# MoE token accumulation: output tensor used as first accumulator, padding rows masked by index bounds, final combine by accumulating DMA

A Trainium2 kernel in raw Bass, reviewed for correctness before it was run.

## The reference

~~~python
import numpy as np
import jax
import jax.numpy as jnp
def _softmax(x, axis=-1):
    return jax.nn.softmax(x, axis=axis)
def _gelu(x):
    return jax.nn.gelu(x, approximate=True)
def _silu(x):
    return jax.nn.silu(x)
def _sigmoid(x):
    return jax.nn.sigmoid(x)
def _layernorm(x, axis=-1, eps=1e-05):
    m = jnp.mean(x, axis=axis, keepdims=True)
    v = jnp.var(x, axis=axis, keepdims=True)
    return (x - m) / jnp.sqrt(v + eps)
def _scatter_add(tgt, idx, src, axis=0):
    return tgt.at[idx].add(src)
def _segment_sum(src, seg, n):
    return jax.ops.segment_sum(src, seg, n)
kernel_name = 'mk_adaln_ffn_d1_seqx_r4_41c87e'
def setup_inputs(seed: int=0):
    np.random.seed(seed)
    _w = jnp.asarray
    def _rec_inputs():
        import jax
        import jax.numpy as jnp
        _rk = jax.random.key(seed)
        x = 7.22e-05 + 1 * jax.random.normal(jax.random.fold_in(_rk, 1), (8, 512, 256), jnp.float32)
        _lenS = 512 - jax.random.randint(jax.random.fold_in(_rk, 7), (8,), 0, max(1, 512 // 4) + 1, jnp.int32)
        _lenS2 = 512 - jax.random.randint(jax.random.fold_in(_rk, 8), (8,), 0, max(1, 512 // 4) + 1, jnp.int32)
        itok_BxS_0_999 = jax.random.randint(jax.random.fold_in(_rk, 11), (8, 512), 0, 250, jnp.int32)
        itok_BxS_0_4 = jax.random.randint(jax.random.fold_in(_rk, 12), (8, 512), 0, 5, jnp.int32)
        cond_512 = 0.00199304 + 1.00034 * jax.random.normal(jax.random.fold_in(_rk, 14), (8, 128), jnp.float32)
        cond_64 = 0.0990542 + 1.04422 * jax.random.normal(jax.random.fold_in(_rk, 15), (8, 64), jnp.float32)
        fside_Bx32_0 = -0.136436 + 0.990155 * jax.random.normal(jax.random.fold_in(_rk, 16), (8, 32), jnp.float32)
        _validS = jnp.arange(512)[None, :] < _lenS[:, None]
        _validS2 = jnp.arange(512)[None, :] < _lenS2[:, None]
        _causal = jnp.tril(jnp.ones((512, 512), dtype=bool))
        mask_BxS_ik0 = jnp.where(jnp.broadcast_to(_validS[:, :], (8, 512)), 0, 1).astype(jnp.int32)
        return (x, itok_BxS_0_999, itok_BxS_0_4, cond_512, cond_64, fside_Bx32_0, mask_BxS_ik0)
    x, itok_BxS_0_999, itok_BxS_0_4, cond_512, cond_64, fside_Bx32_0, mask_BxS_ik0 = _rec_inputs()
    def _L0_cond_setup():
        import jax, jax.numpy as jnp
        import numpy as np
        EPS = 1e-05
        def _ln(x, g, b):
            m = jnp.mean(x, axis=-1, keepdims=True)
            v = jnp.mean((x - m) ** 2, axis=-1, keepdims=True)
            return (x - m) * jax.lax.rsqrt(v + EPS) * g + b
        def _mlp_ln(s, W1, b1, W2, b2, g, b):
            h = jax.nn.silu(s @ W1 + b1) @ W2 + b2
            return _ln(h, g, b)
        key = jax.random.key(seed)
        B, S, D = (4, 512, 256)
        MEM, NOI, RES = (128, 64, 32)
        ks = jax.random.split(key, 40)
        ki = iter(range(40))
        def nrm(shape, scale=0.02):
            return jax.random.normal(ks[next(ki)], shape, jnp.float32) * scale
        def gamma(shape):
            return jnp.ones(shape, jnp.float32) + nrm(shape)
        inp = {'x': jax.random.normal(ks[next(ki)], (B, S, D), jnp.float32), 'pathway_ids': jax.random.randint(ks[next(ki)], (B, S), 0, 250), 'compartment_ids': jax.random.randint(ks[next(ki)], (B, S), 0, 5), 'time_steps': jax.random.randint(ks[next(ki)], (B, S), 0, 5), 'scale_type': jax.random.randint(ks[next(ki)], (B, S), 0, 3), 'memory_state': jax.random.normal(ks[next(ki)], (B, MEM), jnp.float32), 'noise_state': jax.random.normal(ks[next(ki)], (B, NOI), jnp.float32), 'resource_state': jax.random.normal(ks[next(ki)], (B, RES), jnp.float32), 'pw_g': gamma((250, D)), 'pw_b': nrm((250, D)), 'cp_g': gamma((5, D)), 'cp_b': nrm((5, D)), 'tm_g': gamma((5, D)), 'tm_b': nrm((5, D)), 'ms_g': gamma((3, D)), 'ms_b': nrm((3, D)), 'mem_W1': nrm((MEM, D)), 'mem_b1': jnp.zeros((D,)), 'mem_W2': nrm((D, D)), 'mem_b2': jnp.zeros((D,)), 'mem_g': gamma((D,)), 'mem_be': jnp.zeros((D,)), 'noi_W1': nrm((NOI, D)), 'noi_b1': jnp.zeros((D,)), 'noi_W2': nrm((D, D)), 'noi_b2': jnp.zeros((D,)), 'noi_g': gamma((D,)), 'noi_be': jnp.zeros((D,)), 'res_W1': nrm((RES, D)), 'res_b1': jnp.zeros((D,)), 'res_W2': nrm((D, D)), 'res_b2': jnp.zeros((D,)), 'res_g': gamma((D,)), 'res_be': jnp.zeros((D,)), 'int_W1': nrm((6 * D, D)), 'int_b1': jnp.zeros((D,)), 'int_W2': nrm((D, D)), 'int_b2': jnp.zeros((D,)), 'int_g': gamma((D,)), 'int_be': jnp.zeros((D,)), 'aw': jnp.ones((6,), jnp.float32) / 6.0}
        return inp
    _L0_cond_all = _L0_cond_setup()
    _L0_cond_in = {k: v for k, v in _L0_cond_all.items() if k in ('pw_g', 'pw_b', 'cp_g', 'cp_b', 'tm_g', 'tm_b', 'ms_g', 'ms_b', 'mem_W1', 'mem_b1', 'mem_W2', 'mem_b2', 'mem_g', 'mem_be', 'noi_W1', 'noi_b1', 'noi_W2', 'noi_b2', 'noi_g', 'noi_be', 'res_W1', 'res_b1', 'res_W2', 'res_b2', 'res_g', 'res_be', 'int_W1', 'int_b1', 'int_W2', 'int_b2', 'int_g', 'int_be', 'aw')}
    del _L0_cond_all
    def _L0_ffn_setup():
        import jax, jax.numpy as jnp
        import numpy as np
        DIM = 256
        HID = 128
        N_EXPERTS = 16
        TOP_K = 4
        key = jax.random.key(seed)
        ks = jax.random.split(key, 8)
        s = 0.02
        x = jax.random.normal(ks[0], (2, 256, DIM), dtype=jnp.float32)
        gate_w = jax.random.normal(ks[1], (N_EXPERTS, DIM), dtype=jnp.float32) * s
        w1 = jax.random.normal(ks[2], (N_EXPERTS, HID, DIM), dtype=jnp.float32) * s
        w3 = jax.random.normal(ks[3], (N_EXPERTS, HID, DIM), dtype=jnp.float32) * s
        w2 = jax.random.normal(ks[4], (N_EXPERTS, DIM, HID), dtype=jnp.float32) * s
        sw1 = jax.random.normal(ks[5], (HID, DIM), dtype=jnp.float32) * s
        sw3 = jax.random.normal(ks[6], (HID, DIM), dtype=jnp.float32) * s
        sw2 = jax.random.normal(ks[7], (DIM, HID), dtype=jnp.float32) * s
        return {'x': x, 'gate_w': gate_w, 'w1': w1, 'w3': w3, 'w2': w2, 'sw1': sw1, 'sw3': sw3, 'sw2': sw2}
    _L0_ffn_all = _L0_ffn_setup()
    _L0_ffn_in = {k: v for k, v in _L0_ffn_all.items() if k in ('gate_w', 'w1', 'w3', 'w2', 'sw1', 'sw3', 'sw2')}
    del _L0_ffn_all
    return {'x': x, 'itok_BxS_0_999': itok_BxS_0_999, 'itok_BxS_0_4': itok_BxS_0_4, 'cond_512': cond_512, 'cond_64': cond_64, 'fside_Bx32_0': fside_Bx32_0, 'mask_BxS_ik0': mask_BxS_ik0, 'L0_cond_pw_g': _L0_cond_in['pw_g'], 'L0_cond_pw_b': _L0_cond_in['pw_b'], 'L0_cond_cp_g': _L0_cond_in['cp_g'], 'L0_cond_cp_b': _L0_cond_in['cp_b'], 'L0_cond_tm_g': _L0_cond_in['tm_g'], 'L0_cond_tm_b': _L0_cond_in['tm_b'], 'L0_cond_ms_g': _L0_cond_in['ms_g'], 'L0_cond_ms_b': _L0_cond_in['ms_b'], 'L0_cond_mem_W1': _L0_cond_in['mem_W1'], 'L0_cond_mem_b1': _L0_cond_in['mem_b1'], 'L0_cond_mem_W2': _L0_cond_in['mem_W2'], 'L0_cond_mem_b2': _L0_cond_in['mem_b2'], 'L0_cond_mem_g': _L0_cond_in['mem_g'], 'L0_cond_mem_be': _L0_cond_in['mem_be'], 'L0_cond_noi_W1': _L0_cond_in['noi_W1'], 'L0_cond_noi_b1': _L0_cond_in['noi_b1'], 'L0_cond_noi_W2': _L0_cond_in['noi_W2'], 'L0_cond_noi_b2': _L0_cond_in['noi_b2'], 'L0_cond_noi_g': _L0_cond_in['noi_g'], 'L0_cond_noi_be': _L0_cond_in['noi_be'], 'L0_cond_res_W1': _L0_cond_in['res_W1'], 'L0_cond_res_b1': _L0_cond_in['res_b1'], 'L0_cond_res_W2': _L0_cond_in['res_W2'], 'L0_cond_res_b2': _L0_cond_in['res_b2'], 'L0_cond_res_g': _L0_cond_in['res_g'], 'L0_cond_res_be': _L0_cond_in['res_be'], 'L0_cond_int_W1': _L0_cond_in['int_W1'], 'L0_cond_int_b1': _L0_cond_in['int_b1'], 'L0_cond_int_W2': _L0_cond_in['int_W2'], 'L0_cond_int_b2': _L0_cond_in['int_b2'], 'L0_cond_int_g': _L0_cond_in['int_g'], 'L0_cond_int_be': _L0_cond_in['int_be'], 'L0_cond_aw': _L0_cond_in['aw'], 'L0_ffn_gate_w': _L0_ffn_in['gate_w'], 'L0_ffn_w1': _L0_ffn_in['w1'], 'L0_ffn_w3': _L0_ffn_in['w3'], 'L0_ffn_w2': _L0_ffn_in['w2'], 'L0_ffn_sw1': _L0_ffn_in['sw1'], 'L0_ffn_sw3': _L0_ffn_in['sw3'], 'L0_ffn_sw2': _L0_ffn_in['sw2']}
def reference(x, itok_BxS_0_999, itok_BxS_0_4, cond_512, cond_64, fside_Bx32_0, mask_BxS_ik0, L0_cond_pw_g, L0_cond_pw_b, L0_cond_cp_g, L0_cond_cp_b, L0_cond_tm_g, L0_cond_tm_b, L0_cond_ms_g, L0_cond_ms_b, L0_cond_mem_W1, L0_cond_mem_b1, L0_cond_mem_W2, L0_cond_mem_b2, L0_cond_mem_g, L0_cond_mem_be, L0_cond_noi_W1, L0_cond_noi_b1, L0_cond_noi_W2, L0_cond_noi_b2, L0_cond_noi_g, L0_cond_noi_be, L0_cond_res_W1, L0_cond_res_b1, L0_cond_res_W2, L0_cond_res_b2, L0_cond_res_g, L0_cond_res_be, L0_cond_int_W1, L0_cond_int_b1, L0_cond_int_W2, L0_cond_int_b2, L0_cond_int_g, L0_cond_int_be, L0_cond_aw, L0_ffn_gate_w, L0_ffn_w1, L0_ffn_w3, L0_ffn_w2, L0_ffn_sw1, L0_ffn_sw3, L0_ffn_sw2):
    import jax
    import jax.numpy as jnp
    def _L0_cond_ref(x, pathway_ids, compartment_ids, time_steps, scale_type, memory_state, noise_state, resource_state, pw_g, pw_b, cp_g, cp_b, tm_g, tm_b, ms_g, ms_b, mem_W1, mem_b1, mem_W2, mem_b2, mem_g, mem_be, noi_W1, noi_b1, noi_W2, noi_b2, noi_g, noi_be, res_W1, res_b1, res_W2, res_b2, res_g, res_be, int_W1, int_b1, int_W2, int_b2, int_g, int_be, aw):
        import jax, jax.numpy as jnp
        import numpy as np
        EPS = 1e-05
        def _ln(x, g, b):
            m = jnp.mean(x, axis=-1, keepdims=True)
            v = jnp.mean((x - m) ** 2, axis=-1, keepdims=True)
            return (x - m) * jax.lax.rsqrt(v + EPS) * g + b
        def _mlp_ln(s, W1, b1, W2, b2, g, b):
            h = jax.nn.silu(s @ W1 + b1) @ W2 + b2
            return _ln(h, g, b)
        h = _ln(x, pw_g[pathway_ids], pw_b[pathway_ids])
        h = _ln(h, cp_g[compartment_ids], cp_b[compartment_ids])
        t = _ln(x, tm_g[time_steps], tm_b[time_steps])
        m = x + _mlp_ln(memory_state, mem_W1, mem_b1, mem_W2, mem_b2, mem_g, mem_be)[:, None, :]
        n = x + _mlp_ln(noise_state, noi_W1, noi_b1, noi_W2, noi_b2, noi_g, noi_be)[:, None, :]
        r = x + _mlp_ln(resource_state, res_W1, res_b1, res_W2, res_b2, res_g, res_be)[:, None, :]
        s = _ln(x, ms_g[scale_type], ms_b[scale_type])
        w = jax.nn.softmax(aw)
        cat = jnp.concatenate([w[0] * h, w[1] * t, w[2] * m, w[3] * n, w[4] * r, w[5] * s], axis=-1)
        return _mlp_ln(cat, int_W1, int_b1, int_W2, int_b2, int_g, int_be)
    def _L0_ffn_ref(x, gate_w, w1, w3, w2, sw1, sw3, sw2):
        import jax, jax.numpy as jnp
        import numpy as np
        DIM = 256
        HID = 128
        N_EXPERTS = 16
        TOP_K = 4
        bsz, seq_len, dim = x.shape
        xf = x.reshape(-1, dim)
        T = xf.shape[0]
        probs = jax.nn.softmax(xf @ gate_w.T, axis=-1)
        top_w, top_idx = jax.lax.top_k(probs, TOP_K)
        top_w = top_w / jnp.sum(top_w, axis=-1, keepdims=True)
        rows = jnp.arange(T)[:, None]
        combine = jnp.zeros((T, N_EXPERTS), dtype=xf.dtype).at[rows, top_idx].set(top_w)
        h1 = jnp.einsum('td,ehd->teh', xf, w1)
        h3 = jnp.einsum('td,ehd->teh', xf, w3)
        act = jax.nn.silu(h1) * h3
        eout = jnp.einsum('teh,edh->ted', act, w2)
        moe_out = jnp.einsum('ted,te->td', eout, combine)
        shared = jax.nn.silu(xf @ sw1.T) * (xf @ sw3.T) @ sw2.T
        return (moe_out + shared).reshape(bsz, seq_len, dim)
    x = x + _L0_ffn_ref(_L0_cond_ref(x, itok_BxS_0_999, itok_BxS_0_4, itok_BxS_0_4, mask_BxS_ik0, cond_512, cond_64, fside_Bx32_0, L0_cond_pw_g, L0_cond_pw_b, L0_cond_cp_g, L0_cond_cp_b, L0_cond_tm_g, L0_cond_tm_b, L0_cond_ms_g, L0_cond_ms_b, L0_cond_mem_W1, L0_cond_mem_b1, L0_cond_mem_W2, L0_cond_mem_b2, L0_cond_mem_g, L0_cond_mem_be, L0_cond_noi_W1, L0_cond_noi_b1, L0_cond_noi_W2, L0_cond_noi_b2, L0_cond_noi_g, L0_cond_noi_be, L0_cond_res_W1, L0_cond_res_b1, L0_cond_res_W2, L0_cond_res_b2, L0_cond_res_g, L0_cond_res_be, L0_cond_int_W1, L0_cond_int_b1, L0_cond_int_W2, L0_cond_int_b2, L0_cond_int_g, L0_cond_int_be, L0_cond_aw), L0_ffn_gate_w, L0_ffn_w1, L0_ffn_w3, L0_ffn_w2, L0_ffn_sw1, L0_ffn_sw3, L0_ffn_sw2)
    return x
_drawn_inputs = setup_inputs
def setup_inputs(seed=0):
    import zlib
    import numpy as np
    out = dict(_drawn_inputs(seed))
    spreads = {'L0_cond_mem_b1': (0.0, 0.8),
     'L0_cond_mem_b2': (0.0, 0.8),
     'L0_cond_mem_be': (0.0, 0.8),
     'L0_cond_noi_b1': (0.0, 0.8),
     'L0_cond_noi_b2': (0.0, 0.8),
     'L0_cond_noi_be': (0.0, 0.8),
     'L0_cond_res_b1': (0.0, 0.8),
     'L0_cond_res_b2': (0.0, 0.8),
     'L0_cond_res_be': (0.0, 0.8),
     'L0_cond_int_b1': (0.0, 0.8),
     'L0_cond_int_b2': (0.0, 0.441),
     'L0_cond_int_be': (0.0, 0.8),
     'L0_cond_aw': (0.1666666716337204, 0.6)}
    factors = {'cond_512': 8.0,
     'cond_64': 8.0,
     'fside_Bx32_0': 8.0,
     'L0_cond_pw_g': 8.0,
     'L0_cond_pw_b': 8.0,
     'L0_cond_cp_g': 8.0,
     'L0_cond_cp_b': 8.0,
     'L0_cond_tm_g': 8.0,
     'L0_cond_tm_b': 8.0,
     'L0_cond_ms_g': 8.0,
     'L0_cond_ms_b': 8.0,
     'L0_cond_mem_W1': 8.0,
     'L0_cond_mem_W2': 8.0,
     'L0_cond_mem_g': 8.0,
     'L0_cond_noi_W1': 8.0,
     'L0_cond_noi_W2': 8.0,
     'L0_cond_noi_g': 8.0,
     'L0_cond_res_W1': 8.0,
     'L0_cond_res_W2': 8.0,
     'L0_cond_res_g': 8.0,
     'L0_cond_int_W1': 8.0,
     'L0_cond_int_W2': 8.0,
     'L0_cond_int_g': 8.0,
     'L0_ffn_gate_w': 8.0,
     'L0_ffn_w1': 8.0,
     'L0_ffn_w3': 8.0,
     'L0_ffn_w2': 8.0,
     'L0_ffn_sw1': 3.748,
     'L0_ffn_sw3': 4.774,
     'L0_ffn_sw2': 4.657}
    for name, (base, spread) in spreads.items():
        noise = np.random.default_rng([zlib.crc32(name.encode()), seed]).standard_normal(out[name].shape)
        drawn = base * np.exp(spread * noise) if base else spread * noise
        out[name] = jnp.asarray(drawn.astype(out[name].dtype))
    for name, factor in factors.items():
        out[name] = (out[name] * factor).astype(out[name].dtype)
    return out
~~~

## The kernel before

This version passed the check below.

Parts that the change does not touch are left out, as marked.

~~~python
from contextlib import ExitStack
import numpy as np
import concourse.bass as bass
from concourse import mybir
F32 = mybir.dt.float32
F32R = mybir.dt.float32r
BF16 = mybir.dt.bfloat16
I32 = mybir.dt.int32
ALU = mybir.AluOpType
ACT = mybir.ActivationFunctionType
AX = mybir.AxisListType
P = 128
NB, S, D = 8, 512, 256
T = NB * S
TJ = S // P
KT = D // P
NE, TOPK, HID = 16, 4, 128
EPS = 1e-5
BT = 2
BROWS = BT * P
CAP = T + BROWS
ROW = 280
COL_W, COL_TOK = D, D + NE
NACC = 2
NBLK = 80
assert P >= NBLK >= T * TOPK // BROWS + NE - 1 and NBLK % NACC == 0
BIG = 3.0e38
SEL = 64
NC, NM = 5, 3
EW = KT * 2 * HID + D
NLATE = 6
C_ID, C_UP, C_CAP, C_SEL, C_TOK, C_END = 0, 128, 256, 272, 273, 277
def wait_past(eng, sem, value):
    if not isinstance(value, int) or value > 0:
        eng.wait_ge(sem, value)
class Shared:
    pass
def build(nc, x, pw_ids, sel_ids, pw_tab, consts, aw, int_w1, int_w2, int_b1, norm_bc,
          tabs, tab_b, gate, mlp_in, mlp_w1, mlp_w2, mlp_b2, mlp_cols, experts, out):
    xlist = nc.dram_tensor("xlist", [NE * CAP + BROWS, ROW], F32, kind="Internal").ap()
    accs = [nc.dram_tensor(f"acc{a}", [T + BROWS, D], F32, kind="Internal").ap() for a in range(NACC)]
    x_b = x.rearrange("(b j p) d -> p b j d", j=TJ, p=P)
    out_b = out.rearrange("(b j p) d -> p b j d", j=TJ, p=P)
    acc_b = [a[0:T, :].rearrange("(b j p) d -> p b j d", j=TJ, p=P) for a in accs]
    acc_r = [a[0:T, :].rearrange("(b r) d -> b r d", b=NB) for a in accs]
    x_r = x.rearrange("(b r) d -> b r d", b=NB)
    with ExitStack() as whole:
        sems = {}
        def sem(name):
            sems[name] = whole.enter_context(nc.semaphore(name))
            return sems[name]
        def psum(name, shape):
            return whole.enter_context(nc.psum_tensor(name, shape, F32))
        def sb(name, shape, dt=F32):
            return whole.enter_context(nc.sbuf_tensor(name, shape, dt))
        wff_at = -(-nc.sbuf_base // 32) * 32
        wff = sb("wff", [P, NE, 2, EW], F32R)
        cst = sb("cst", [P, C_END])
        base = sb("base", [P, NE])
        table = sb("table", [1, 2 * NBLK], I32)
        ident = cst[:, C_ID:C_ID + P]
        banks = [psum(f"bank{i}", [P, 512]) for i in range(8)]
        late = wff[:, NE - NLATE:NE, :, :].rearrange("p e h c -> p (e h c)")
        xs = late[:, 0:2 * 8 * S].rearrange("p (h k s) -> p h k s", h=2, k=8)
        g = Shared()
        g.x_flat = x
        g.x_b, g.x_r, g.out_b, g.out_flat, g.acc_b, g.acc_r = x_b, x_r, out_b, out, acc_b, acc_r
        g.accs, g.xlist, g.pw_ids, g.sel_ids, g.pw_tab, g.consts = accs, xlist, pw_ids, sel_ids, pw_tab, consts
        g.aw, g.int_w1, g.int_w2, g.int_b1, g.norm_bc, g.tabs = aw, int_w1, int_w2, int_b1, norm_bc, tabs
        g.tab_b, g.gate, g.mlp_in, g.mlp_w1, g.mlp_w2, g.mlp_b2 = tab_b, gate, mlp_in, mlp_w1, mlp_w2, mlp_b2
        g.mlp_cols, g.experts, g.wff, g.cst, g.base = mlp_cols, experts, wff, cst, base
        g.ident, g.banks, g.xs, g.wff_at, g.table = ident, banks, xs, wff_at, table
        tokens_block(nc, g, sem)
        experts_block(nc, g, sem)
        sum_block(nc, g, sem)
def tokens_block(nc, g, sem):
    wff, cst, base, ident, xs = g.wff, g.cst, g.base, g.ident, g.xs
    T0, T1, G0, G1, H0, H1, Y0, Y1 = g.banks
    tb, gb, hb, yb = [T0, T1], [G0, G1], [H0, H1], [Y0, Y1]
    with ExitStack() as ctx:
        def sb(name, shape, dt=F32):
            return ctx.enter_context(nc.sbuf_tensor(name, shape, dt))
        wsh = sb("wsh", [P, 2, EW], F32R)
        wint = sb("wint", [P, 2, 8, D], F32R)
        wout = sb("wout", [P, 2, KT, D], F32R)
        wgate = sb("wgate", [P, 2, KT, NE], F32R)
        tab = sb("tab", [SEL, 4, D], F32R)
        btab = sb("btab", [SEL, D], F32R)
        ones = sb("ones", [SEL, P], F32R)
        ones_bf = sb("ones_bf", [P, P], BF16)
# ... lines 91 to 184 left out
        s_h, s_ss, s_sa, s_ahi, s_alo = sem("shared_h"), sem("shared_silu"), sem("shared_act"), sem("shared_hi"), sem("shared_lo")
        s_ys, s_ysh, s_acc, s_st = sem("shared_y"), sem("shared_out"), sem("sums_begun"), sem("shared_stored")
        s_k, s_pk, s_ak, s_ek = sem("dve_setup"), sem("pool_setup"), sem("act_setup"), sem("pe_setup")
        s_go = sem("wait_held")
# ... lines 189 to 196 left out
        LATE = NE - NLATE
        front_mem = [gt[:].rearrange("p j c -> p (j c)"), hhT[:].rearrange("p k s -> p (k s)"),
                     prod[:].rearrange("p q s -> p (q s)")]
        late_stage = [front_mem[0][:, 0:EW], front_mem[0][:, EW:2 * EW], front_mem[1][:, 0:EW], front_mem[2][:, 0:EW]]
        assert len(late_stage) == NLATE - 2
        SETUP_EXPERTS = 1
        NCHUNK = NE + 1
        def pads(eng, of):
            eng.wait_ge(s_route, R_PADROW)
            for e in of:
                r = eng.value_load(padrow[0:1, e:e + 1], min_val=e * CAP, max_val=e * CAP + T)
                eng.dma_start(g.xlist[bass.ds(r, BROWS), :].rearrange("(p t) c -> p t c", t=BT), padtile).then_inc(s_pads, 16)
        def batches(eng, step):
            for n in (0, 1):
# ... lines 211 to 214 left out
            for n in (NB - 2, NB - 1):
                step(n, n % 2, True, n < NB - 1, False)
        block = ctx.enter_context(nc.Block())
        @block.sync
        def _(sp):
            def load_front(n):
# ... lines 221 to 232 left out
            def start_sums(n):
                sp.dma_start(g.acc_r[1][bass.ds(n, 1), :, :], g.x_r[bass.ds(n, 1), :, :]).then_inc(s_acc, 16)
            def store_shared(n):
                held_wait(sp, s_ysh, KT * (n + 1))
                sp.dma_start(g.acc_b[0][:, bass.ds(n, 1), :, :].rearrange("p o j d -> p (o j) d"), ysh[:]).then_inc(s_st, 16)
            load_pid(0, 0)
            load_front(0)
            sp.dma_start(cst[:], g.consts).then_inc(s_c1, 16)
            sp.dma_start(awt, g.aw).then_inc(s_c1, 16)
            sp.dma_start(rawtab[:], g.tabs).then_inc(s_c1, 16)
            sp.dma_start(m_in, g.mlp_in).then_inc(s_c3, 16)
            sp.dma_start(m_cols, g.mlp_cols).then_inc(s_c3, 16)
            sp.dma_start(m_w1[:], g.mlp_w1).then_inc(s_c3, 16)
            sp.dma_start(m_w2[:], g.mlp_w2).then_inc(s_c3, 16)
            sp.dma_start(m_b2[:], g.mlp_b2).then_inc(s_c3, 16)
            sp.dma_start(raw[:], g.int_w1).then_inc(s_c2, 16)
            sp.dma_start(rawtb[:], g.tab_b).then_inc(s_c4, 16)
            sp.dma_start(b1, g.int_b1).then_inc(s_c4, 16)
            sp.dma_start(nbc[:], g.norm_bc).then_inc(s_c5, 16)
            sp.dma_start(rawg[:], g.gate).then_inc(s_c5, 16)
            sp.dma_start(rawo[:], g.int_w2).then_inc(s_c5, 16)
            load_pid(1, 1)
            load_front(1)
            for c in (0, 1):
                load_chunk(c, (c - 1) % NCHUNK, c % 2)
            for c in range(2, SETUP_EXPERTS + 1):
                load_chunk(c, c - 1, c % 2)
            for a in range(NACC):
                sp.dma_start(g.accs[a][T:T + BROWS, :], g.x_flat[0:BROWS, :]).then_inc(s_acc, 16)
            def step(n, par, prev, front, ahead):
                start_sums(n)
                c = n + SETUP_EXPERTS + 1
                if front:
                    load_chunk(c, c - 1, (par + SETUP_EXPERTS + 1) % 2)
                if ahead:
                    load_front(n + 2)
                    load_pid(n + 2, par)
                if prev:
                    store_shared(n - 1)
            batches(sp, step)
            for e in range(SETUP_EXPERTS + NB - 1, LATE):
                load_chunk(e + 1, e, (e + 1) % 2)
            sp.wait_ge(s_hhT, KT * NB)
            sp.wait_ge(s_plo, 6 * NB)
            for e, dst in enumerate(late_stage, LATE + 2):
                sp.dma_start(dst, g.experts[e, :, :]).then_inc(s_late, 16)
            for e in (LATE, LATE + 1):
                load_chunk(e + 1, e, (e + 1) % 2)
            pads(sp, range(0, NE // 2))
            sp.wait_ge(s_route, R_PAD)
            sp.dma_start(g.xlist[NE * CAP:NE * CAP + BROWS, :].rearrange("(p t) c -> p t c", t=BT), padtile).then_inc(s_pads, 16)
            store_shared(NB - 1)
            sp.wait_ge(s_acc, 16 * (NACC + NB))
            sp.wait_ge(s_st, 16 * (NB + 1))
            sp.wait_ge(s_pads, 16 * (NE + 1))
        @block.gpsimd
        def _(pool):
            pool.memset(neghalf[:], -0.5).then_inc(s_pk, 1)
            pool.memset(ones_bf[:], 1.0).then_inc(s_pk, 1)
            def rstd(rs, ve, s_ve, s_rs, n):
                pool.wait_ge(s_ve, n + 1)
                pool.tensor_tensor(rs[:], ve[:], neghalf[:, 0:TJ], ALU.pow).then_inc(s_rs, 1)
            def gathers(n, par):
                pool.wait_ge(s_pid[par], 8 * (n - par) + 16)
                wait_past(pool, s_hhT, KT * n)
                held(pool)
                for j in range(TJ):
                    pool.indirect_dma_start(gt[:, j, :], None, g.pw_tab,
                                            bass.IndirectOffsetOnAxis(ap=pid[:, par, j:j + 1], axis=0)).then_inc(s_gt, 16)
            def shift(n):
                pool.wait_ge(s_u1, n + 1)
                pool.tensor_tensor(gt[:, :, 0:D], gt[:, :, 0:D], gt[:, :, D:2 * D], ALU.add).then_inc(s_u2, 1)
            def scatter(n, par, first, last):
                if first == 0:
                    pool.wait_ge(s_pay, n + 1)
                    pool.wait_ge(s_idx, n + 1)
                    held(pool)
                for q in range(first, last):
                    j, k = q // TOPK, q % TOPK
                    pool.indirect_dma_start(g.xlist, bass.IndirectOffsetOnAxis(ap=idx[par][:, j, k:k + 1], axis=0),
                                            pay[par][:, j, :], None).then_inc(s_sc[par], 16)
            gathers(0, 0)
            pool.wait_ge(s_pk, 2)
            rstd(rs1, ve1, s_ve1, s_rs1, 0)
            shift(0)
            rstd(rs2, ve2, s_ve2, s_rs2, 0)
            pool.wait_ge(s_k, K_MVE)
            pool.tensor_tensor(tmp[0:96, 1:2], tmp[0:96, 0:1], neghalf[0:96, 0:1], ALU.pow).then_inc(s_pk, 1)
            rstd(rs1, ve1, s_ve1, s_rs1, 1)
            gathers(1, 1)
            def step(n, par, prev, front, ahead):
# ... lines 324 to 335 left out
                if prev:
                    scatter(n - 1, 1 - par, 11, 16)
            batches(pool, step)
            scatter(NB - 1, 1, 0, 16)
            for p in (0, 1):
                pool.wait_ge(s_sc[p], 16 * TOPK * TJ * (NB // 2))
        @block.scalar
        def _(act):
            def x_hi(n, h):
# ... lines 345 to 499 left out
            pads(act, range(NE // 2, NE))
        @block.tensor
        def _(pe):
            def three(out, l, r, start=True, stop=True):
                pe.matmul(out, l(0), r(0), start=start, stop=False)
                pe.matmul(out, l(0), r(1), start=False, stop=False)
                return pe.matmul(out, l(1), r(0), start=False, stop=stop)
            def turn(h, src):
                for j in range(TJ):
# ... lines 509 to 539 left out
            def hidden(n, h, ks=(0, 1, 4, 5, 6, 7, 2, 3)):
                pe.wait_ge(s_xlo, KT * (n + 1))
                pe.wait_ge(s_plo, 6 * n + 4)
                if h == 0 and ks[0] == 0:
                    wait_past(pe, s_ysh, 2 * (n - 1))
                    for i in (0, 1):
                        mm = pe.matmul(hb[i][:], btab[:, i * P:(i + 1) * P], oh[:], start=True, stop=False)
                    mm.then_inc(s_ohu, 1)
                for k in ks:
                    if h == 0 and k == 2:
                        pe.wait_ge(s_plo, 6 * (n + 1))
                    mm = three(hb[h][:], lambda w: wint[:, w, k, h * P:(h + 1) * P], lambda w: xs[:, w, k, :],
                               start=False, stop=(k == 3))
                if ks[-1] == 3:
                    mm.then_inc(s_hid, 1)
            def second(n):
# ... lines 556 to 558 left out
                for j in range(TJ):
                    o = yb[j // 2][:, (j % 2) * D:(j % 2 + 1) * D]
                    for k in range(KT):
                        three(o, lambda w: ssp[:, w, k, j * P:(j + 1) * P], lambda w: wout[:, w, k, :],
                              start=(k == 0), stop=False)
                    pe.matmul(o, ones[:], tab[:, 3, :], start=False, stop=True).then_inc(s_y2, 1)
            def logits(n):
                pe.wait_ge(s_chi, KT * (n + 1))
# ... lines 567 to 584 left out
            def ranks(n):
                pe.wait_ge(s_top, TOPS * n + 6)
                pe.matmul(Y1[:, 0:TJ * NE], upper[:], mask[:].rearrange("p j e -> p (j e)"), start=True, stop=False,
                          skip_group_check=True)
                for d in range(1, TJ):
                    pe.matmul(Y1[:, d * NE:TJ * NE], ones_bf[:], mask[:, 0:TJ - d, :].rearrange("p j e -> p (j e)"),
                              start=False, stop=(d == TJ - 1), skip_group_check=True)
                for j in range(TJ):
                    mm = pe.matmul(Y1[:, TJ * NE:(TJ + 1) * NE], ones_bf[:], mask[:, j, :], start=(j == 0),
# ... lines 594 to 623 left out
            for q, (t, w) in enumerate(((0, 0), (1, 1), (2, 5))):
                for k in range(KT):
                    mm = pe.matmul(Y0[0:SEL, 0:D], rawtb[:, t, k, :], raw[:, w, k, :], start=(q + k == 0),
                                   stop=(q == 2 and k == KT - 1))
            mm.then_inc(s_ek, 1)
            for q in range(2, 4):
# ... lines 630 to 691 left out
        def _(v):
            def stats(n, src, st, mv, ve, s_bn, s_mv, s_ve, s_src=None):
                for j in range(TJ):
                    if s_src is not None and j % 2 == 0:
                        v.wait_ge(s_src, TJ * n + j + 2)
                    v.bn_stats(st[:, j, :], src(j)).then_inc(s_bn, 1)
# ... lines 698 to 702 left out
                v.wait_ge(s_mv, TJ * (n + 1))
                v.tensor_scalar(ve[:], mv[:, :, 1:2].rearrange("p j o -> p (j o)"), EPS, None, ALU.add).then_inc(s_ve, 1)
            def x_stats(n):
                v.wait_ge(s_x, 16 * (n + 1))
# ... lines 707 to 744 left out
            def c_rows(n, par):
# ... lines 746 to 750 left out
                for j in range(TJ):
                    v.scalar_tensor_tensor(pay[par][:, j, 0:D], pay[par][:, j, 0:D], rs3[:, j:j + 1], nbc[:, 1, :],
                                           ALU.mult, ALU.add).then_inc(s_cn, 1)
            def c_lo(n, h):
                v.wait_ge(s_chi, KT * n + h + 1)
# ... lines 756 to 774 left out
            def top_second(n, par):
# ... lines 776 to 778 left out
                tok = pay[par][:, :, COL_TOK:COL_TOK + 1].bitcast(I32)
                v.tensor_scalar(tok, tok, float(2 * S), None, ALU.add).then_inc(s_top, 1)
                v.wait_ge(s_top, TOPS * n + 7)
                v.tensor_reduce(exs[:], ex[:], AX.X, ALU.add).then_inc(s_top, 1)
                v.wait_ge(s_rank, n + 1)
                v.tensor_tensor(slot[:], Y1[:, 0:TJ * NE].rearrange("p (j e) -> p j e", j=TJ),
                                base[:].rearrange("p (o e) -> p o e", o=1).broadcast_to((P, TJ, NE)), ALU.add).then_inc(s_top, 1)
                v.wait_ge(s_top, TOPS * n + 10)
                v.reciprocal(exs[:], exs[:]).then_inc(s_top, 1)
# ... lines 788 to 794 left out
                ins.then_inc(s_top, 1)
                v.tensor_tensor(base[:], base[:], Y1[:, TJ * NE:(TJ + 1) * NE], ALU.add).then_inc(s_top, 1)
                v.wait_ge(s_top, TOPS * n + 14)
                v.tensor_scalar(idx[par][:], slot8[:, :, 0:TOPK], -1.0, None, ALU.add).then_inc(s_idx, 1)
            def shared_act(n):
                v.wait_ge(s_ss, n + 1)
# ... lines 801 to 834 left out
            k(v.tensor_scalar(w6, awt, tmp[:, 2:3], None, ALU.subtract))
            assert count[0] == K_AWD, count
            k(v.tensor_copy(upper[:], cst[:, C_UP:C_UP + P]))
            k(v.tensor_scalar(ones[:], cst[0:SEL, C_UP:C_UP + P], 0.0, 1.0, ALU.mult, ALU.add))
            x_shift(0)
            v.wait_ge(s_ak, 1)
            k(v.tensor_reduce(tmp[:, 3:4], w6, AX.X, ALU.add))
            seen()
            k(v.reciprocal(tmp[:, 4:5], tmp[:, 3:4]))
# ... lines 844 to 848 left out
            k(v.tensor_tensor(tab[32:64, :, :], rawtab[32:64, :, :], tabhi[32:64, :, :].bitcast(F32), ALU.subtract))
            assert count[0] == K_TAB, count
            for h in (0, 1):
                x_lo(0, h)
# ... lines 853 to 863 left out
            seen()
            k(v.tensor_tensor(wm[:], raw[:, 2, :, :], raw[:, 3, :, :], ALU.add))
            seen()
            k(v.tensor_tensor(wm[:], wm[:], raw[:, 4, :, :], ALU.add))
            assert count[0] == K_WM, count
            h_shift(0)
            v.wait_ge(s_ek, 2)
            v.wait_ge(s_c3, 80)
            k(v.tensor_tensor(m_b2[:], H1[0:96, 0:D], m_b2[:], ALU.add))
            seen()
            k(v.bn_stats(tmp[0:96, 8:14], m_b2[:]))
            seen()
            k(v.bn_aggr(tmp[0:96, 14:16], tmp[0:96, 8:14]))
            seen()
            k(v.tensor_scalar(tmp[0:96, 0:1], tmp[0:96, 15:16], EPS, None, ALU.add))
            assert count[0] == K_MVE, count
            v.wait_ge(s_pk, 3)
            k(v.tensor_scalar(m_b2[:], m_b2[:], tmp[0:96, 14:15], tmp[0:96, 1:2], ALU.subtract, ALU.mult))
            assert count[0] == K_MLN, count
            x_stats(1)
            for q in range(2, 4):
# ... lines 885 to 891 left out
            for i in range(3):
                for kt in range(KT):
                    ins = v.tensor_scalar(m_t[:, i, kt, :], Y1[:, kt * 96 + 32 * i:kt * 96 + 32 * i + NB],
                                          m_cols[:, 1, kt, i:i + 1], m_cols[:, 2, kt, i:i + 1], ALU.mult, ALU.add)
            k(ins)
            assert count[0] == K_MT, count
            x_shift(1)
            for q in range(2, 4):
# ... lines 900 to 909 left out
            for h in range(KT):
                ins = v.tensor_scalar(vbias[:, h, :], H0[:, h * NB:(h + 1) * NB], b1[:, h:h + 1], None, ALU.add)
            k(ins)
            assert count[0] == K_VB, count
            v.wait_ge(s_ak, 6)
            v.tensor_tensor(wgate[:, 1, :, :], rawg[:], wgate[:, 0, :, :].bitcast(F32), ALU.subtract)
# ... lines 916 to 921 left out
            for p in (0, 1):
                ins = v.tensor_scalar(pay[p][:, :, COL_TOK:COL_TOK + 1].bitcast(I32),
                                      cst[:, C_TOK:C_TOK + TJ].rearrange("p (j o) -> p j o", o=1), float((p - 2) * S),
                                      None, ALU.add)
            k(ins)
            assert count[0] == K_END, count
            seen()
            for c in range(SETUP_EXPERTS + 1):
                split_lo(c, wsh if c == 0 else wff, None if c == 0 else c - 1, c % 2)
            def step(n, par, prev, front, ahead):
# ... lines 932 to 960 left out
                c_stats(n)
                if prev and (not isinstance(n, int) or n >= 2):
                    v.wait_ge(s_sc[par], 8 * TOPK * TJ * (n - par))
                if front:
# ... lines 965 to 986 left out
            for t in range(BT):
                r(v.tensor_scalar(padtile[:, t, COL_TOK:COL_TOK + 1].bitcast(I32), cst[:, C_TOK:C_TOK + 1], float(BT),
                                  float(T + t), ALU.mult, ALU.add))
            assert count[0] == R_PAD, count
            r(v.tensor_scalar(padrow, base[0:1, :], -1.0, None, ALU.add))
            assert count[0] == R_PADROW, count
            shared_act(NB - 1)
            shared_lo(NB - 1)
# ... lines 995 to 1001 left out
            known()
            r(v.tensor_scalar(nblk, cnt, 1.0 / BROWS, (BROWS / 2 - 0.5) / BROWS, ALU.mult, ALU.add))
            known()
            r(v.tensor_scalar(nblk, nblk, 2.0 ** 23, None, ALU.add))
            known()
            r(v.tensor_scalar(nblk, nblk, 2.0 ** 23, None, ALU.subtract))
# ... lines 1008 to 1010 left out
            for d in (1, 2, 4, 8):
                known()
                r(v.tensor_tensor(cum[1 - src][:, NE:], cum[src][:, NE:], cum[src][:, NE - d:2 * NE - d], ALU.add))
                src = 1 - src
            known()
            r(v.tensor_scalar(done, cum[src][:, NE:], blk, None, ALU.is_le))
            known()
            r(v.tensor_tensor(dblk, done, nblk, ALU.mult))
            r(v.tensor_reduce(route[:, 0:1], done, AX.X, ALU.add))
            known()
            r(v.tensor_reduce(start_blk, dblk, AX.X, ALU.add))
            known()
            r(v.tensor_tensor(start_blk, blk, start_blk, ALU.subtract))
            r(v.tensor_scalar(route[:, 1:2], route[:, 0:1], float(CAP), None, ALU.mult))
            known()
            r(v.scalar_tensor_tensor(route[:, 1:2], start_blk, float(BROWS), route[:, 1:2], ALU.mult, ALU.add))
            r(v.tensor_scalar(route[:, 0:1], route[:, 0:1], float(NE - 1), None, ALU.min))
            known()
            r(v.tensor_scalar(route[:, 1:2], route[:, 1:2], float(NE * CAP), None, ALU.min))
            assert count[0] == R_ROUTE, count
            v.wait_ge(s_cols, 1)
            v.tensor_copy(table[:].rearrange("p (q b) -> p q b", q=2), T0[0:1, 0:2 * P].rearrange("p (q b) -> p q b", q=2)[:, :, 0:NBLK]).then_inc(s_table, 1)
            v.wait_ge(s_table, 1)
            for e in (LATE, LATE + 1):
                split_lo(e + 1, wff, e, (e + 1) % 2)
            for e, src in enumerate(late_stage, LATE + 2):
                v.wait_ge(s_split_hi, e + 2)
                v.tensor_tensor(wff[:, e, 1, :], src, wff[:, e, 0, :].bitcast(F32), ALU.subtract).then_inc(s_split_lo, 1)
K_AWD, K_TAB, K_WM, K_MVE, K_MLN, K_MT, K_VB, K_END = 3, 9, 12, 16, 17, 19, 21, 25
TOPS = 14
def kslot(q):
    return (4, 5, 6, 7, 2, 3)[q]
RING = 4
SKEW = 4
R_PAD, R_PADROW, R_ROUTE = 3, 4, 24
assert NBLK % RING == 0 and RING % NACC == 0 and SKEW == RING
def experts_block(nc, g, sem):
    wff, ident, table = g.wff, g.ident, g.table
    X, H, A, Y = g.banks[0:2], g.banks[2:4], g.banks[4:6], g.banks[6:8]
    with ExitStack() as ctx:
        def sb(name, shape, dt=F32):
            return ctx.enter_context(nc.sbuf_tensor(name, shape, dt))
        rows = [sb(f"rows{i}", [P, BT, ROW]) for i in range(2 * RING)]
        xT = [sb(f"xT{i}", [P, 2, KT * BROWS], F32R) for i in (0, 1)]
        sil = [sb(f"sil{i}", [P, BT, HID]) for i in (0, 1)]
        act_t = [sb(f"act{i}", [P, BT, HID]) for i in (0, 1)]
        aT = [sb(f"aT{i}", [P, 2, BROWS], F32R) for i in (0, 1)]
        y = [sb(f"y{i}", [P, BT, D]) for i in range(RING)]
        s_in = [sem(f"rows_in{i}") for i in range(2 * RING)]
        s_xT, s_xhi, s_xlo = sem("rows_turned"), sem("rows_hi"), sem("rows_lo")
        s_h, s_sil, s_act = sem("expert_h"), sem("expert_silu"), sem("expert_act")
        s_aT, s_ahi, s_alo = sem("act_turned"), sem("act_hi"), sem("act_lo")
        s_y, s_yout = sem("expert_y"), sem("expert_y_out")
        s_add = [sem(f"added{i}") for i in range(NACC)]
        s_go = sem("expert_wait_held")
        ADDED = 16 * BT
        def held(eng):
            eng.sem_inc(s_go, 1)
        def schedule(eng, step):
            for s in range(2 * RING):
                step(s, s, [i <= s for i in range(SKEW + 1)])
            with eng.Fori(0, NBLK // (2 * RING) - 1) as m:
                for q in range(2 * RING):
                    step(2 * RING * m + (2 * RING + q), q, [True] * (SKEW + 1))
            for s in range(NBLK, NBLK + SKEW):
                step(s, s % (2 * RING), [i > s - NBLK for i in range(SKEW + 1)])
        block = ctx.enter_context(nc.Block())
        @block.sync
        def _(sp):
            def load(b, q):
                r = sp.value_load(table[0:1, bass.ds(b + NBLK, 1)], min_val=0, max_val=NE * CAP)
                sp.dma_start(rows[q][:], g.xlist[bass.ds(r, BROWS), :].rearrange("(p t) c -> p t c", t=BT)).then_inc(s_in[q], 16)
            for b in range(2 * RING):
                load(b, b)
            with sp.Fori(0, NBLK // (2 * RING) - 1) as m:
                for q in range(2 * RING):
                    sp.wait_ge(s_add[q % NACC], ADDED * (2 * RING // NACC) * m + ADDED * (q // NACC + 1))
                    held(sp)
                    load(2 * RING * m + (2 * RING + q), q)
        @block.gpsimd
        def _(pool):
            def add(b, q, turn):
                pool.wait_ge(s_yout, b + 1)
                wait_past(pool, s_add[q % NACC], ADDED * turn)
                held(pool)
                for t in range(BT):
                    pool.indirect_dma_start(g.accs[q % NACC], bass.IndirectOffsetOnAxis(
                        ap=rows[q][:, t, COL_TOK:COL_TOK + 1].bitcast(I32), axis=0), y[q % RING][:, t, :], None,
                        compute_op=ALU.add).then_inc(s_add[q % NACC], 16)
            for b in range(2 * RING):
                add(b, b, b // NACC)
            with pool.Fori(0, NBLK // (2 * RING) - 1) as m:
                for q in range(2 * RING):
                    add(2 * RING * m + (2 * RING + q), q, (2 * RING // NACC) * m + (2 * RING + q) // NACC)
            for a in range(NACC):
                pool.wait_ge(s_add[a], ADDED * (NBLK // NACC))
        @block.scalar
        def _(act):
            def step(s, q, on):
                if on[4]:
                    b, i = s - SKEW, (q - SKEW) % RING
                    act.wait_ge(s_y, b + 1)
                    wait_past(act, s_add[i % NACC], (s - q) * (ADDED // NACC) + ADDED * ((q - SKEW - RING) // NACC + 1))
                    held(act)
                    act.activation(y[i][:].rearrange("p t d -> p (t d)"), Y[i % 2][:], ACT.Copy).then_inc(s_yout, 1)
                if on[0]:
                    act.wait_ge(s_xT, s + 1)
                    act.activation(xT[q % 2][:, 0, :], X[q % 2][:], ACT.Copy).then_inc(s_xhi, 1)
                if on[1]:
                    b, i = s - 1, (q - 1) % 2
                    act.wait_ge(s_h, b + 1)
                    act.activation(sil[i][:], H[i][:].rearrange("p (t c) -> p t c", t=BT)[:, :, 0:HID], ACT.Silu).then_inc(s_sil, 1)
                if on[2]:
                    b, i = s - 2, q % 2
                    act.wait_ge(s_aT, b + 1)
                    act.activation(aT[i][:, 0, :], A[i][:, 0:BROWS], ACT.Copy).then_inc(s_ahi, 1)
            schedule(act, step)
        @block.tensor
        def _(pe):
            def step(s, q, on):
                if on[0]:
                    n = 2 * RING
                    pe.wait_ge(s_in[q], 16 * (s // n) + 16 if isinstance(s, int) else (16 // n) * (s - q) + 16)
                    for k in range(KT):
# ... lines 1135 to 1138 left out
                if on[1]:
# ... lines 1140 to 1142 left out
                    for t in range(BT):
                        for k in range(KT):
                            at = (k * BT + t) * P
                            for x, w in ((0, 0), (0, 1), (1, 0)):
                                mm = pe.matmul(H[i][:, t * 2 * HID:(t + 1) * 2 * HID], xT[i][:, x, at:at + P],
                                               wff[:, bass.ds(e, 1), w, k * 2 * HID:(k + 1) * 2 * HID],
                                               start=(k == 0 and x + w == 0), stop=(k == KT - 1 and x == 1))
                    mm.then_inc(s_h, 1)
                if on[2]:
# ... lines 1152 to 1165 left out
            schedule(pe, step)
        @block.vector
        def _(v):
            def step(s, q, on):
                if on[0]:
                    i = q % 2
                    v.wait_ge(s_xhi, s + 1)
                    v.tensor_tensor(xT[i][:, 1, :], X[i][:], xT[i][:, 0, :].bitcast(F32), ALU.subtract).then_inc(s_xlo, 1)
                if on[1]:
                    b, i = s - 1, (q - 1) % 2
                    e = v.value_load(table[0:1, bass.ds(b, 1)], min_val=0, max_val=NE - 1)
                    v.wait_ge(s_sil, b + 1)
                    held(v)
                    for t in range(BT):
                        ins = v.scalar_tensor_tensor(
                            act_t[i][:, t, :], sil[i][:, t, :], rows[(q - 1) % (2 * RING)][:, t, bass.ds(e + COL_W, 1)],
                            H[i][:, t * 2 * HID + HID:(t + 1) * 2 * HID], ALU.mult, ALU.mult)
                    ins.then_inc(s_act, 1)
                if on[2]:
                    b, i = s - 2, q % 2
                    v.wait_ge(s_ahi, b + 1)
                    v.tensor_tensor(aT[i][:, 1, :], A[i][:, 0:BROWS], aT[i][:, 0, :].bitcast(F32), ALU.subtract).then_inc(s_alo, 1)
            schedule(v, step)
def sum_block(nc, g, sem):
    with ExitStack() as ctx:
        parts = [[ctx.enter_context(nc.sbuf_tensor(f"part{n}_{a}", [P, TJ, D], F32)) for a in range(NACC)] for n in range(NB)]
        s_part = [sem(f"parts_in{n}") for n in range(NB)]
        s_sum, s_out = sem("sums"), sem("out")
        block = ctx.enter_context(nc.Block())
        @block.sync
        def _(sp):
            for n in range(NB):
                for a in range(NACC):
                    sp.dma_start(parts[n][a][:], g.acc_b[a][:, n, :, :]).then_inc(s_part[n], 16)
        @block.scalar
        def _(act):
            for n in range(NB):
                act.wait_ge(s_sum, n + 1)
                act.dma_start(g.out_b[:, n, :, :], parts[n][0][:]).then_inc(s_out, 16)
            act.wait_ge(s_out, 16 * NB)
        @block.vector
        def _(v):
            for n in range(NB):
                v.wait_ge(s_part[n], 16 * NACC)
                v.tensor_tensor(parts[n][0][:], parts[n][0][:], parts[n][1][:], ALU.add).then_inc(s_sum, 1)
def kernel(**inputs):
    import numpy as _np
    import concourse.bacc as _bacc
    from concourse import mybir as _mybir
    from concourse.bass_utils import run_bass_kernel_spmd as _run
    a = {k: _np.asarray(v) for k, v in inputs.items()}
    f32 = _np.float32
    def cond(name):
        return a["L0_cond_" + name]
    def ktiles(w):
        return w.reshape(-1, P, w.shape[-1]).transpose(1, 0, 2)
    def columns(v):
        return v.reshape(KT, P).T
    c9, c4, mk = a["itok_BxS_0_999"], a["itok_BxS_0_4"], a["mask_BxS_ik0"]
    sel_ids = _np.zeros((SEL, NB, S), c4.dtype)
    tabs = _np.zeros((SEL, 4, D), f32)
    tab_b = _np.zeros((P, 3, KT, SEL), f32)
    consts = _np.zeros((P, C_END), f32)
    consts[:, C_SEL] = -1
    for r in (0, 32):
        sel_ids[r:r + NC] = c4
        sel_ids[r + NC:r + NC + NM] = mk
        consts[r:r + NC, C_SEL] = _np.arange(NC)
        consts[r + NC:r + NC + NM, C_SEL] = _np.arange(NM)
# ... lines 1235 to 1249 left out
    for i, (name, s) in enumerate((("mem", "cond_512"), ("noi", "cond_64"), ("res", "fside_Bx32_0"))):
# ... lines 1251 to 1253 left out
        mlp_b2[32 * i:32 * i + 32] = cond(name + "_b2")
        for q, part in enumerate(("_b1", "_g", "_be")):
            mlp_cols[:, q, :, i] = columns(cond(name + part))
    w1 = _np.concatenate([a["L0_ffn_w1"], a["L0_ffn_sw1"][None]])
    w3 = _np.concatenate([a["L0_ffn_w3"], a["L0_ffn_sw3"][None]])
# ... lines 1259 to 1278 left out
    arrays = {k: _np.ascontiguousarray(v) for k, v in arrays.items()}
    nc = _bacc.Bacc("TRN2", target_bir_lowering=False, num_devices=1)
    args = {k: nc.dram_tensor(k + "_in", v.shape, _mybir.dt.from_np(v.dtype), kind="ExternalInput").ap()
            for k, v in arrays.items()}
    out = nc.dram_tensor("out_dram", (T, D), _mybir.dt.float32, kind="ExternalOutput").ap()
# ... lines 1284 to 1287 left out
~~~

## The change

The first of the two DRAM accumulators becomes the output tensor itself, so the shared-expert result and half of the expert results land where they are finally needed. The 256 spare rows that used to catch padding tokens go away; the scatter-add instead carries an index bound and drops tokens at or beyond `T`. The closing block then loads only the second accumulator and adds it into the output with accumulating DMAs from the GpSimd queue. This removes two initialising DMAs, half of the final loads, eight vector adds and eight plain stores.

~~~diff
--- before.py
+++ after.py
@@ -37,13 +37,13 @@
     pass
 def build(nc, x, pw_ids, sel_ids, pw_tab, consts, aw, int_w1, int_w2, int_b1, norm_bc,
           tabs, tab_b, gate, mlp_in, mlp_w1, mlp_w2, mlp_b2, mlp_cols, experts, out):
     xlist = nc.dram_tensor("xlist", [NE * CAP + BROWS, ROW], F32, kind="Internal").ap()
-    accs = [nc.dram_tensor(f"acc{a}", [T + BROWS, D], F32, kind="Internal").ap() for a in range(NACC)]
+    accs = [out] + [nc.dram_tensor(f"acc{a}", [T, D], F32, kind="Internal").ap() for a in range(1, NACC)]
     x_b = x.rearrange("(b j p) d -> p b j d", j=TJ, p=P)
     out_b = out.rearrange("(b j p) d -> p b j d", j=TJ, p=P)
-    acc_b = [a[0:T, :].rearrange("(b j p) d -> p b j d", j=TJ, p=P) for a in accs]
-    acc_r = [a[0:T, :].rearrange("(b r) d -> b r d", b=NB) for a in accs]
+    acc_b = [a.rearrange("(b j p) d -> p b j d", j=TJ, p=P) for a in accs]
+    acc_r = [a.rearrange("(b r) d -> b r d", b=NB) for a in accs]
     x_r = x.rearrange("(b r) d -> b r d", b=NB)
     with ExitStack() as whole:
         sems = {}
         def sem(name):
@@ -62,9 +62,8 @@
         banks = [psum(f"bank{i}", [P, 512]) for i in range(8)]
         late = wff[:, NE - NLATE:NE, :, :].rearrange("p e h c -> p (e h c)")
         xs = late[:, 0:2 * 8 * S].rearrange("p (h k s) -> p h k s", h=2, k=8)
         g = Shared()
-        g.x_flat = x
         g.x_b, g.x_r, g.out_b, g.out_flat, g.acc_b, g.acc_r = x_b, x_r, out_b, out, acc_b, acc_r
         g.accs, g.xlist, g.pw_ids, g.sel_ids, g.pw_tab, g.consts = accs, xlist, pw_ids, sel_ids, pw_tab, consts
         g.aw, g.int_w1, g.int_w2, g.int_b1, g.norm_bc, g.tabs = aw, int_w1, int_w2, int_b1, norm_bc, tabs
         g.tab_b, g.gate, g.mlp_in, g.mlp_w1, g.mlp_w2, g.mlp_b2 = tab_b, gate, mlp_in, mlp_w1, mlp_w2, mlp_b2
@@ -256,10 +255,8 @@
             for c in (0, 1):
                 load_chunk(c, (c - 1) % NCHUNK, c % 2)
             for c in range(2, SETUP_EXPERTS + 1):
                 load_chunk(c, c - 1, c % 2)
-            for a in range(NACC):
-                sp.dma_start(g.accs[a][T:T + BROWS, :], g.x_flat[0:BROWS, :]).then_inc(s_acc, 16)
             def step(n, par, prev, front, ahead):
                 start_sums(n)
                 c = n + SETUP_EXPERTS + 1
                 if front:
@@ -281,9 +278,9 @@
             pads(sp, range(0, NE // 2))
             sp.wait_ge(s_route, R_PAD)
             sp.dma_start(g.xlist[NE * CAP:NE * CAP + BROWS, :].rearrange("(p t) c -> p t c", t=BT), padtile).then_inc(s_pads, 16)
             store_shared(NB - 1)
-            sp.wait_ge(s_acc, 16 * (NACC + NB))
+            sp.wait_ge(s_acc, 16 * NB)
             sp.wait_ge(s_st, 16 * (NB + 1))
             sp.wait_ge(s_pads, 16 * (NE + 1))
         @block.gpsimd
         def _(pool):
@@ -1042,9 +1039,9 @@
     return (4, 5, 6, 7, 2, 3)[q]
 RING = 4
 SKEW = 4
 R_PAD, R_PADROW, R_ROUTE = 3, 4, 24
-assert NBLK % RING == 0 and RING % NACC == 0 and SKEW == RING
+assert NBLK % RING == 0 and NACC == 2 and RING % NACC == 0 and SKEW == RING
 def experts_block(nc, g, sem):
     wff, ident, table = g.wff, g.ident, g.table
     X, H, A, Y = g.banks[0:2], g.banks[2:4], g.banks[4:6], g.banks[6:8]
     with ExitStack() as ctx:
@@ -1095,9 +1092,9 @@
                 held(pool)
                 for t in range(BT):
                     pool.indirect_dma_start(g.accs[q % NACC], bass.IndirectOffsetOnAxis(
                         ap=rows[q][:, t, COL_TOK:COL_TOK + 1].bitcast(I32), axis=0), y[q % RING][:, t, :], None,
-                        compute_op=ALU.add).then_inc(s_add[q % NACC], 16)
+                        bounds_check=T - 1, oob_is_err=False, compute_op=ALU.add).then_inc(s_add[q % NACC], 16)
             for b in range(2 * RING):
                 add(b, b, b // NACC)
             with pool.Fori(0, NBLK // (2 * RING) - 1) as m:
                 for q in range(2 * RING):
@@ -1187,28 +1184,22 @@
                     v.tensor_tensor(aT[i][:, 1, :], A[i][:, 0:BROWS], aT[i][:, 0, :].bitcast(F32), ALU.subtract).then_inc(s_alo, 1)
             schedule(v, step)
 def sum_block(nc, g, sem):
     with ExitStack() as ctx:
-        parts = [[ctx.enter_context(nc.sbuf_tensor(f"part{n}_{a}", [P, TJ, D], F32)) for a in range(NACC)] for n in range(NB)]
-        s_part = [sem(f"parts_in{n}") for n in range(NB)]
-        s_sum, s_out = sem("sums"), sem("out")
+        part = [ctx.enter_context(nc.sbuf_tensor(f"part{n}", [P, TJ, D], F32)) for n in range(NB)]
+        s_part = [sem(f"part_in{n}") for n in range(NB)]
+        s_out = sem("out")
         block = ctx.enter_context(nc.Block())
         @block.sync
         def _(sp):
             for n in range(NB):
-                for a in range(NACC):
-                    sp.dma_start(parts[n][a][:], g.acc_b[a][:, n, :, :]).then_inc(s_part[n], 16)
-        @block.scalar
-        def _(act):
+                sp.dma_start(part[n][:], g.acc_b[1][:, n, :, :]).then_inc(s_part[n], 16)
+        @block.gpsimd
+        def _(pool):
             for n in range(NB):
-                act.wait_ge(s_sum, n + 1)
-                act.dma_start(g.out_b[:, n, :, :], parts[n][0][:]).then_inc(s_out, 16)
-            act.wait_ge(s_out, 16 * NB)
-        @block.vector
-        def _(v):
-            for n in range(NB):
-                v.wait_ge(s_part[n], 16 * NACC)
-                v.tensor_tensor(parts[n][0][:], parts[n][0][:], parts[n][1][:], ALU.add).then_inc(s_sum, 1)
+                pool.wait_ge(s_part[n], 16)
+                pool.dma_start(g.out_b[:, n, :, :], part[n][:], accum_op=ALU.add).then_inc(s_out, 16)
+            pool.wait_ge(s_out, 16 * NB)
 def kernel(**inputs):
     import numpy as _np
     import concourse.bacc as _bacc
     from concourse import mybir as _mybir
~~~

## The check

The check is the build for the chip, then a run in the instruction-level simulator with its race detector on. The run must end, and the outputs must be finite and agree with the reference within bounds. The ways it can end:

A. it passes
B. a data race: two accesses to the same memory (SBUF, PSUM or DRAM) that nothing orders, a PSUM bank conflict among them
C. a semaphore race: a wait that different increments can meet, or an increment or clear that is not ordered with a wait and can change what the wait sees
D. deadlock or hang: instructions wait on each other for ever, whether the build finds the cycle, the simulator stops, or the run times out
E. NaN or inf turns up in an output or on the way
F. wrong values: finite, but they differ from the reference by more than the check allows
G. a read of memory that was never written or still holds another tile's data, or an access out of bounds
H. the build refuses the kernel: no space, an operand or instruction that the hardware rules do not allow, or a check of the builder such as low-precision accumulation
I. the chip stops the program with an error

## The review, before the run

**Dropped padding rows (least trust).** Padding tokens come from `padtile`: `BT * C_TOK + T + t`, which is 4096 to 4351. Both accumulators now have exactly `T` = 4096 rows, so every padding index lies outside them.
- The scatter carries `bounds_check=T - 1, oob_is_err=False`. With an inclusive bound of 4095 the last real token (batch 7, j=3, p=127, index 4095) is kept and 4096 upward is skipped. An exclusive bound would lose row 4095.
- At most 4096·4/256 + 15 = 79 of the 80 blocks are real. The rest read the tail at `NE * CAP`, so their scatters drop all 128 rows. The DMA must still raise `s_add` by 16. If it did not, `pool.wait_ge(s_add[a], ADDED * (NBLK // NACC))` would hang. Completion increments belong to the DMA rather than to rows, so this should hold.

**Contents of `out` before it is added to.** An accumulate reads its destination, so every row needs an earlier write. `store_shared` runs for n = 0..6 under `prev` and for n = 7 at the end. `acc_b[0]` now maps those eight stores onto all 4096 rows of `out`. SP waits `s_st >= 16 * (NB + 1)` before leaving the block. That line is unchanged and passed before, so the ninth increment is in code left out. `acc1` is filled by eight `start_sums`, each writing 512 rows of x.

**`s_acc` count.** The two tail DMAs gave 32. Without them the eight `start_sums` give 128, and the wait is now `16 * NB` = 128. It waits for the total, so completion order does not matter.

**Scatter-add ordering.** Turn k on an accumulator waits `s_add[q % NACC] >= 32·k`, so every earlier add to that tensor has landed. The two DMAs of one turn (`t` = 0, 1) touch different rows, because an expert lists a token once. Padding rows now touch nothing. The final count is 32·40 = 1280 per accumulator. `rows` and `y` are reused on the same `s_add` waits as before.

**Final block.** The expert block ends with Pool waiting for both `s_add` totals, and then the block boundary. The old reads of both accumulators relied on the same order.
- SP loads `acc1` batch n into its own `part[n]` and raises `s_part[n]` to 16.
- Pool waits for that 16 before `pool.dma_start(g.out_b[:, n, :, :], part[n][:], accum_op=ALU.add)`.
- The eight accumulates cover disjoint 512-row ranges, so no read-modify-write overlaps another. No other DMA touches `out` then.
- `s_out` reaches 128 and is waited for only as a total. Nothing overwrites `part`.

**Legality.** The Trainium skill's DMA page allows accumulate only on the GpSimd software queue, and this DMA is issued there. No dtype cast occurs. Each contiguous run is 256 fp32, below the 2048-element accumulate limit. There are 512 runs per DMA, or 32 per engine plus completion. The keyword differs from the indirect form's `compute_op`, a small builder risk.

**Space and names.** `part` takes 8 × 4 KiB = 32 KiB per partition, half of before. Semaphore names stay unique. `x_flat` is dropped; its only visible use is the removed loop.

**Layout.** `acc_b` and `acc_r` of a `[T, D]` tensor equal the old `[0:T]` views. `out` is already an AP, so `accs = [out] + ...` mixes nothing.

**Numerics.** out = (shared + even blocks) + (x + odd blocks) in fp32, with the same grouping as before. Padding rows added nothing to real rows before and add nothing now.

**Uninitialised reads.** No one reads the removed tail rows. Skipped rows of `y` come from initialised padding.

Chances: A 79%, B 4%, C 1%, D 3%, E 1%, F 3%, G 4%, H 4%, I 1%.
Forecast: A.

## The result

The version passed the check.

## Which parts matter

Each of these was run through the same check:

- the change without its part at lines 260 to 285 (from `for a in range(NACC):`) of the kernel before: was refused by the build ("IndexError: slice (Some(4096), Some(4352), None) for dimension 0 is out of range [0, 4096] for [4096, 256] /   line 1277, in kernel: build(nc, out=out, **args) /   line 72, in build: tokens_block(nc, g, sem)")
- the change without its part at lines 1191 to 1210 (from `parts = [[ctx.enter_context(nc.sbuf_tensor(f"part{n}_{a}", [P, TJ, D],`) of the kernel before: passed the check

## Why

The version passed, so the places below held in the simulator. The reasons are read from the code, except where a run is named.

**Padding rows.** Each row of `padtile` carries the value built by `float(BT), float(T + t), ALU.mult, ALU.add`. If the first `C_TOK` column holds the partition number (its fill is left out), these values are 4096 to 4351.
- Each tensor in `accs` now has `T` = 4096 rows, so no row exists for them. `bounds_check=T - 1, oob_is_err=False` drops them.
- At most 79 of the 80 blocks hold real tokens. At least one block reads the tail at `NE * CAP`, and all of its rows are dropped.
- The run ended, so Pool's final waits for `ADDED * (NBLK // NACC)` = 1280 on each `s_add` were met. Scatters that drop rows, even all of them, therefore raised their full 16 in the simulator.
- A bound that excluded 4095 would lose the last token's routed sum. The pass fits an inclusive bound. The tolerance is not shown, so one lost row is not strictly ruled out.
- The scatter without its bound was not run.

**Spare rows and their initialisation go together.** With the old loop kept, the build stopped with "slice (Some(4096), Some(4352), None) for dimension 0 is out of range [0, 4096] for [4096, 256]". Shrinking the accumulators forces the loop's removal.
- The wait must move too. The eight `start_sums` give 16 · 8 = 128, which is `16 * NB`.
- The old `16 * (NACC + NB)` = 160 could not be reached once the loop was gone, so SP would wait for ever. That slip alone was not run, because the left-out part covered loop and wait together and failed at the slice.

**`out` as accumulator 0.** The eight `store_shared` calls write all 4096 rows of `out` before anything adds to it. SP leaves the tokens block only after `sp.wait_ge(s_st, 16 * (NB + 1))`. The ninth increment on `s_st` is in lines left out; the same wait passed before the change.

**Successive scatter-adds.** `wait_past(pool, s_add[q % NACC], ADDED * turn)` makes each turn wait until every earlier add to that accumulator has landed. The two DMAs of one turn name different tokens, since an expert's list holds a token once. Without that wait, two read-modify-writes of one token's row could overlap.

**Final combine.** Pool ends the experts block by waiting for both `s_add` totals, and the block boundary follows. SP then loads `acc1` into eight separate `part` tiles. Pool waits `pool.wait_ge(s_part[n], 16)` before each accumulating DMA.
- The eight DMAs cover disjoint 512-row ranges of `out`, so they need no order among themselves. Pool's wait for `16 * NB` = 128 on `s_out` collects all eight.
- With the old closing block kept (load both parts, add on VectorE, store to `out_b`), the check also passed. As far as the check shows, the accumulating DMA is therefore a free choice here. Using `out` as accumulator 0 passed with either ending.

**Not settled.** No run separates the bound, the `s_acc` count or the order of the scatters. The lines left out also hide what the padding rows of `y` contain and what the ninth increment on `s_st` covers.

## On a chip

A simulator pass leaves open whether a scatter-add that drops some or all of its rows still raises its full 16 on a chip; nothing shown settles this. The Trainium skill's page "DMA: Bandwidth & Descriptors" says that an accumulate reads its destination and writes it later with nothing holding the bytes between, so results there rest on the completion waits (`s_st` and `s_add` among them), on each scatter naming a real token once, and on the disjoint row ranges in the code.

## The review in hindsight

The review forecast A, and that was right. The deciding step was to list every access to the two accumulators now that one of them is `out`: who first writes all 4096 rows, what separates successive scatter-adds, and what precedes the closing accumulate. It backed this with counts that close exactly: 128 for `s_acc`, 1280 for each `s_add`, 128 for `s_out`.

It also put the least trust in the right place, the dropped padding rows, and worked out that at least one block drops everything. Two links stayed conditional. "With an inclusive bound of 4095 the last real token" is kept, but no printed line says the bound is inclusive. "Completion increments belong to the DMA rather than to rows, so this should hold" rests on no line either. The run shows that the second held in the simulator and is consistent with the first, so the doubt left in the chances was fair.

The index range 4096 to 4351 was stated as fact, though it depends on the contents of the `C_TOK` column, whose fill is left out. The concern about the `accum_op` keyword was reasonable and is closed by the pass.

## What to carry to other kernels

When spare rows of a tensor are removed, find every slice, index and semaphore total that counted on them: here the kept initialising loop was refused by the build, and the total of the wait fell from 160 to 128. When an output becomes an accumulator, show that the write of every row has landed before the first add. Show too that an accumulate and any other access of the same rows are separated by a completion wait, and that one DMA names a row once, since the Trainium skill's DMA page says nothing holds the bytes between the accumulate's read and its write.
